# A change to a kernel

A Trainium2 kernel in raw Bass for eight cores. Each change is traced through the code before it is run; then its result is given, and at the end why.

## The inputs

From the reference program:

~~~python
kernel_name = 'mk_seq_postln_d1_jaxref_r8_c134c4'
~~~

The reference program's inputs, by name, type and shape, before any split over the cores:

~~~text
L0_attn_x: float32 [4, 512, 256]
L0_attn_w_q: float32 [256, 2048]
L0_attn_b_q: float32 [2048]
L0_attn_w_down: float32 [256, 64]
L0_attn_b_down: float32 [64]
L0_attn_w_up: float32 [64, 1024]
L0_attn_b_up: float32 [1024]
L0_attn_w_o: float32 [2048, 256]
L0_attn_b_o: float32 [256]
L0_attn_qn_w: float32 [128]
L0_attn_kn_w: float32 [128]
L0_attn_gate_w: float32 [16, 128, 128]
L0_attn_gate_b: float32 [16, 128]
L0_ffn_w1: float32 [1024, 256]
L0_ffn_b1: float32 [1024]
L0_ffn_w2: float32 [256, 1024]
L0_ffn_b2: float32 [256]
~~~

## The kernel

This version passes the check below. Parts that the changes do not touch are left out, as marked.

~~~python
from contextlib import ExitStack
import numpy as np
import concourse.bass as bass
from concourse import mybir
F32 = mybir.dt.float32
F32R = mybir.dt.float32r
BF16 = mybir.dt.bfloat16
ALU = mybir.AluOpType
ACT = mybir.ActivationFunctionType
AX_X = mybir.AxisListType.X
P = 128
B, T, DIM = 4, 512, 256
HEADS, HD = 16, 128
NKV = 4
GROUP = HEADS // NKV
LATENT = 64
TOPK = 64
SEL_DIM = 64
SOFTCAP = 30.0
RMS_EPS = 1e-6
LN_EPS = 1e-5
QUANT_EPS = 1e-8
DFF = 1024
KD = DIM // P
NF = DFF // P
NQ = HEADS * HD
NK = NKV * HD
CORES = 8
STRIDE = CORES // B
TQ = T // STRIDE
NT = T // P
NQT = TQ // P
STEP = P // STRIDE
PIECE = [TQ - STEP * kt for kt in range(NT)]
GAP = STEP
HALF = 6 * STEP
CW = 2 * HALF
COL = [HALF + GAP + STEP, GAP, GAP + PIECE[1], HALF + GAP]
DW = CW - 2 * GAP
DCOL = [c - GAP * (1 + (c >= HALF)) for c in COL]
PAIRED = GROUP
PAIR_COL = [0, 2 * GAP, 2 * (GAP + PIECE[1]), 2 * (GAP + PIECE[1] + PIECE[2])]
BIG = 1.0e5
MASKED = -1.0e30
TAKEN = -3.0e38
ROUNDS = TOPK // 8
SEL_W = [P * STRIDE * (j + 1) for j in range(NQT)]
SEL_AT = [0, SEL_W[0]]
ORDER = [64 * a + 2 * i + c for a in range(2) for c in range(2) for i in range(32)]
PARTNER = [64 * a + 2 * i + 1 - c for a in range(2) for c in range(2) for i in range(32)]
C_EYE, C_CAUSAL = 0, P
C_OFFDIAG = C_CAUSAL + P * STRIDE
C_END = C_OFFDIAG + P * STRIDE
UNITS = [("q0",), ("K", 0), ("Q", (1, 2, 3), 0), ("Q", (1, 2, 3), 1)]
for _g in range(1, NKV):
    UNITS += [("K", _g)] + [("Q", tuple(range(GROUP * _g, GROUP * _g + GROUP)), j) for j in range(NQT)]
NU = len(UNITS)
DIRECT = 2
ROTATED_DVE = {0, 1, 7, 8, 9, 10, 11, 12}
SUM_DVE = {1}
SCALED_COPY = {2, 3, 4, 5}
LATE_SCALES = {0: 6, 7: 12}
SCALE_DVE = {1, *LATE_SCALES.values()}
SPLIT_UNIT = UNITS.index(("K", 1))
QS_SLOTS = 6
LOOK = 4
LATE_ROTATIONS = {1: 7, 2: 8, 3: 9, 4: 10, 5: 11, 6: 12}
GATED_FIRST = {4, 5}
LATE_TURNS = {1: 6, 2: 7, 3: 8, 4: 9, 6: 10, 7: 11, 8: 12}
WARM = 6
BRIDGE = 6
TAIL_BRIDGE = 12
def unit_width(i):
    u = UNITS[i]
    return NQT if u[0] == "q0" else NT if u[0] == "K" else len(u[1])
def unit_of_head(h):
    g = h // GROUP
    return 1 if h == 0 else 3 if g == 0 else 3 * g + 3
def slope(h):
    start = 2.0 ** (-2.0 ** (-(np.log2(HEADS) - 3)))
    return float(start * start ** h)
# ... lines 82 to 101 left out
def layer_program(nc, x_down, x_wq, rows, w_up, w_o, gate_w, w1, w2, small, norm_w, table, dist, trig, out):
    with ExitStack() as ctx:
        def sb(name, shape, dt=F32):
            return ctx.enter_context(nc.sbuf_tensor(name, shape, dt))
        def sem(name):
            return ctx.enter_context(nc.semaphore(name))
# ... lines 108 to 119 left out
        V = sb("V_and_twos", [P, NT, NKV, HD + 1])
# ... lines 121 to 126 left out
        D = sb("distance", [P, DW])
# ... lines 128 to 132 left out
        yq = sb("y_rows", [P, 2, NQT, HD])
        yn = sb("y_T", [P, 2, TQ])
        gt = sb("gate_tanh", [P, 2, TQ])
        yg = sb("y_gated", [P, 2, TQ])
        NB = NQ + 2 * DIM
        BC, UPC = NB // P, 2 * NK // P
# ... lines 139 to 142 left out
        NSMALL = HEADS + 1 + NF
# ... lines 144 to 146 left out
        rstd = sb("rstd", [P, NU, 4])
        mhalf = sb("minus_half", [P, 4])
        den = sb("recip_den", [P, 2, NQT])
        top8 = sb("top8", [P, NQT, 8])
        with ExitStack() as early:
            qs = early.enter_context(nc.sbuf_tensor("unrotated", [P, QS_SLOTS, 4 * HD], F32))
            qn = early.enter_context(nc.sbuf_tensor("rotated", [P, 2, 4 * HD], F32))
        w12q = sb("ternary_weights", [P, 2, KD * DFF], F32R)
        HSLOTS, FFN_LAG = 4, 4
        CHUNK = 512
        CHUNKS = KD * DFF // CHUNK
        hr = sb("h_hi_lo", [P, HSLOTS, 2, TQ], F32R)
        stats = sb("bn_stats", [P, 2, NQT, 6])
        mv = sb("mean_var", [P, 2, NQT, 2])
        lnv = sb("ln_var", [P, 2, NQT])
        shift = sb("ln_shift", [P, 1])
        lnr = sb("ln_rstd", [P, 2, NQT])
        wsum = sb("w_abs_sums", [P, 4])
        wscale = sb("w_half_scale", [P, 4])
# ... lines 166 to 174 left out
        ident = con[:, C_EYE:C_CAUSAL]
        gb, bd, b1s = cols[:, 0:HEADS], cols[:, HEADS:HEADS + 1], cols[:, HEADS + 1:HEADS + 1 + NF]
        th_flat = th[:, :, :].rearrange("p s c -> p (s c)")
        trig_in = th_flat[:, 0:(NT + NQT) * HD].rearrange("p (c n h) -> p c n h", c=2, n=NT + NQT)
# ... lines 179 to 186 left out
        KEY_COS, KEY_SIN, ROW_COS, ROW_SIN = 0, NT, 2 * NT, 2 * NT + NQT
        ps = ctx.enter_context(nc.psum_tensor("psum", [P, 8, 512], F32))
        s_ps = ps[:, 0:2, :].rearrange("p a b -> p (a b)")[:, 0:CW]
        UNIT_BANKS = (7, 3, 2)
        v_ps = ps[:, 4, :]
        mask_ps = (ps[:, 4, :].bitcast(BF16), ps[:, 6, :].bitcast(BF16))
        Y_BANKS = (4, 2)
        yT_ps = ps[:, 5, 0:TQ]
        Z_ALONE = max(LATE_TURNS) + 1
        pair_ps = (ps[:, 3, :], ps[:, 0:2, :].rearrange("p a b -> p (a b)"))
        o_ps = ps[:, 7, :]
        H_BANKS = (2, 3, 6, 5)
        f_ps = (ps[:, 4, 0:DIM], ps[:, 7, 0:DIM])
        COMPARED_AT = {8: 0, 10: 2, 11: 4, 14: 6}
        TERNARY_AT = {9: (0, 1), 11: (2, 3), 13: (4,), 14: (5,), 15: (6,), 16: (7,)}
        WEIGHT_SUMS = (3, 5, 7, 9)
        MEAN_AT, MEAN_COL = (6, 10), NQT * (HD + 1)
        def turn_bank(i):
            return 5 if i in (0, 2, 4) else 6
        def turn_before(i):
            return {0: 0, 1: 0, 2: 1, 3: 2, 4: 3, 5: 4}.get(i, i)
# ... lines 208 to 247 left out
        sin_done = [sem(f"sin_done{i}") for i in range(NU)]
        added = [sem(f"added{i}") for i in range(NU)]
        scaled = [sem(f"scaled{i}") for i in range(NU)]
        turned = sem("turned")
        kq_lo = sem("kq_lo")
        kq_ready = sem("kq_ready")
        v_mm = sem("v_mm")
        v_ready = sem("v_ready")
        sel_mm = sem("sel_mm")
        sel_ready = [sem(f"sel_ready{j}") for j in range(NQT)]
        topk_link = [sem(f"topk_link{j}") for j in range(NQT)]
        nsel_done = sem("nsel_done")
        mask_turned = sem("mask_turned")
        D_done = sem("D_done")
        scores_mm = sem("scores_mm")
        capped = sem("capped")
        biased_done = sem("biased_done")
        probs_done = sem("probs_done")
        pv_done = sem("pv_done")
        rden_link = sem("rden_link")
        yq_done = sem("yq_done")
        yt_done = sem("yt_done")
        yn_done = sem("yn_done")
        gate_mm = sem("gate_mm")
        gt_done = sem("gt_done")
        yg_done = sem("yg_done")
        out_mm = sem("out_mm")
        fabs_done = sem("fabs_done")
        fscale_link = sem("fscale_link")
        compared_here = sem("compared_here")
        compared = sem("compared")
        ternary_done = sem("ternary_done")
        st1_link = sem("st1_link")
        lnv_done = sem("lnv_done")
        lnr_done = sem("lnr_done")
        x1_done = [sem(f"x1_done{j}") for j in range(NQT)]
        x1t_done = sem("x1t_done")
        xh_done = sem("xh_done")
        xl_done = sem("xl_done")
        h_mm = sem("h_mm")
        h_done = sem("h_done")
        hhi_done = sem("hhi_done")
        hlo_done = sem("hlo_done")
        f2_mm = sem("f2_mm")
        st2_link = sem("st2_link")
        joined = sem("joined")
        shift_done = sem("shift_done")
        y_done = [sem(f"y_done{j}") for j in range(NQT)]
        block = ctx.enter_context(nc.Block())
        def blocks(ap):
            return ap.rearrange("p (n d) -> p n d", d=HD)
        def live(ap):
            return ap.rearrange("p (a k c) -> p a k c", a=2, c=STEP)[:, :, GAP // STEP:, :]
        def capped_head(s):
            return th[:, s // 2 % 2, :].rearrange("p (k a c) -> p k a c", a=2, c=STEP)[:, :, s % 2, :]
        def halves(ap):
            return ap.rearrange("p (a k) c -> p a k c", a=2)
        def query_col(kt, q):
            return COL[kt] + q - STEP * kt
        def z_psum(s):
            return ps[:, 6, 0:TQ] if s >= Z_ALONE else ps[:, 5, TQ:2 * TQ]
        def unit_psum(i):
            return ps[:, UNIT_BANKS[i % 3], 0:HD * unit_width(i)]
        def unit_source(i):
            return unit_psum(i) if i < DIRECT else qs[:, (i - DIRECT) % QS_SLOTS, 0:HD * unit_width(i)]
        def unit_turned(i):
            src = ps[:, turn_bank(i), 0:HD * unit_width(i)]
            if UNITS[i][0] in ("q0", "K"):
                return src
            return blocks(src) if UNITS[i][1][0] < PAIRED else src.rearrange("p (n c) -> p n c", n=GROUP // 2)
        def unit_dest(i, part=0):
            u = UNITS[i]
            if u[0] == "q0":
                return qT[:, 0, :]
            if u[0] == "K":
                return kT[:, :] if u[1] == 0 else kTs[:, u[1] - 1, part, :]
            if u[1][0] < PAIRED:
                return qT[:, u[1][0]:u[1][0] + len(u[1]), P * u[2]:P * (u[2] + 1)]
            return qTs[:, u[1][0] // GROUP - 1, :, part, 2 * P * u[2]:2 * P * (u[2] + 1)]
        def unit_table(i, which):
            kind = UNITS[i][0]
            n = unit_width(i)
            if kind == "K":
                return rope[:, (KEY_COS, KEY_SIN)[which]:(KEY_COS, KEY_SIN)[which] + NT, :]
            at = (ROW_COS, ROW_SIN)[which]
            if kind == "q0":
                return rope[:, at:at + NQT, :]
            return rope[:, at + UNITS[i][2], :].unsqueeze(1).broadcast_to([P, n, HD])
        def half_blocks(ap, c):
            return ap.rearrange("p n (a c i) -> p n a c i", a=2, c=2)[:, :, :, c, :]
        def rotated_cos(eng, ops, i):
            n = unit_width(i)
            if i < DIRECT:
                eng.wait_ge(squared, i + 1)
            else:
                eng.wait_ge(copied, i - DIRECT + 1)
            if i >= 2:
                eng.wait_ge(added[i - 2], 1)
            eng.wait_ge(key_tables if UNITS[i][0] == "K" else row_tables, 4)
            ops.tensor_tensor(blocks(rot[:, i % 2, 0, 0:HD * n]), blocks(unit_source(i)), unit_table(i, 0),
                              ALU.mult).then_inc(cos_done[i], 1)
        def rotated_sin(eng, ops, i):
            n = unit_width(i)
            if i < DIRECT:
                eng.wait_ge(squared, i + 1)
            else:
                eng.wait_ge(copied, i - DIRECT + 1)
            if i >= 2:
                eng.wait_ge(added[i - 2], 1)
            eng.wait_ge(key_tables if UNITS[i][0] == "K" else row_tables, 4)
            for c in range(2):
                ops.tensor_tensor(half_blocks(blocks(rot[:, i % 2, 1, 0:HD * n]), c), half_blocks(blocks(unit_source(i)), 1 - c),
                                  half_blocks(unit_table(i, 1), c), ALU.mult).then_inc(sin_done[i], 1)
        def rotated_sum(eng, ops, i):
            n = unit_width(i)
            eng.wait_ge(cos_done[i], 1)
            eng.wait_ge(sin_done[i], 2)
            if i >= 2:
                eng.wait_ge(turned, i - 1)
            s = qn[:, i % 2, 0:HD * n]
            ops.tensor_tensor(s, rot[:, i % 2, 0, 0:HD * n], rot[:, i % 2, 1, 0:HD * n], ALU.add).then_inc(added[i], 1)
        def unit_scaled(eng, ops, i):
            n = unit_width(i)
            s = qn[:, i % 2, 0:HD * n]
            eng.wait_ge(added[i], 1)
            eng.wait_ge(rstd_done, i + 1)
            ops.tensor_tensor(blocks(s), blocks(s), rstd[:, i, 0:n].unsqueeze(2).broadcast_to([P, n, HD]),
                              ALU.mult).then_inc(scaled[i], 1)
        WQ_HEADS = [1, 3, 4, 4, 4]
        WQ_AT = [KD * HD * sum(WQ_HEADS[:i]) for i in range(6)]
        def wq_piece(i):
            return wq[:, WQ_AT[i]:WQ_AT[i + 1]].rearrange("p (k n) -> p k n", k=KD)
# ... lines 380 to 410 left out
        def _(pe):
            def mm(o, lhsT, rhs, start, stop):
                return pe.matmul(o, lhsT, rhs, start=start, stop=stop, skip_group_check=True)
            def warm_up():
                pe.wait_ge(setup_dve, 1)
                for _ in range(WARM):
                    mm(ps[:, 5, 0:P], ones[:], ones[:], True, True)
            def latent():
                for k in range(KD):
                    pe.wait_ge(xk_in[k], 16)
                    m = mm(v_ps, wdn[:, k, :], xkT[:, k, :], k == 0, k == KD - 1)
                m.then_inc(lat_mm, 1)
            def project(i, half=None):
# ... lines 424 to 429 left out
                if u[0] == "K":
# ... lines 431 to 439 left out
                    for j in range(NT):
                        t = slice(P * j, P * (j + 1))
                        mm(o[:, t], latA[:, t], wA[:, w], True, False)
                        m = mm(o[:, t], latB[:, t], wB[:, w], False, True)
                else:
                    piece = 0 if u[0] == "q0" else 1 + u[1][0] // GROUP
                    pe.wait_ge(wq_in[piece], 16)
                    n = 1 if u[0] == "q0" else len(u[1])
                    first = 0 if u[0] == "q0" else HD * u[1][0]
                    for a, j in enumerate(range(NQT) if u[0] == "q0" else (u[2],)):
                        oj = o[:, HD * n * a:HD * n * (a + 1)]
                        for k in range(KD) if half is None else (half,):
                            mm(oj, xqT[:, k, P * j:P * (j + 1)], wq_piece(piece)[:, k, :], k == 0, False)
                        if half == 0:
# ... lines 454 to 458 left out
            def values_of(j):
                if j == 0:
                    pe.wait_ge(wup_lo_rest, 1)
                pe.wait_ge(v_ready, j)
                mm(v_ps, latA[:, P * j:P * (j + 1)], wA[:, NK:2 * NK], True, False)
                mm(v_ps, latB[:, P * j:P * (j + 1)], wB[:, NK:2 * NK], False, True).then_inc(v_mm, 1)
            def turn(i):
                pe.wait_ge(added[i] if i in SCALED_COPY else scaled[i], 1)
                if i == 0:
                    pe.wait_ge(con_in, 16)
# ... lines 469 to 473 left out
                for n in range(unit_width(i)):
                    if UNITS[i][0] == "Q" and i > SPLIT_UNIT:
                        pair = ps[:, turn_bank(i), 2 * HD * (n // 2):2 * HD * (n // 2 + 1)]
                        o = pair.rearrange("p (b a c) -> p b a c", a=2, c=STEP)[:, :, n % 2, :]
                    else:
                        o = ps[:, turn_bank(i), HD * n:HD * (n + 1)]
                    m = pe.transpose(o, qn[:, i % 2, HD * n:HD * (n + 1)], ident)
                m.then_inc(turned, 1)
            def selection_scores(j):
                if j == 0:
                    pe.wait_ge(kq_ready, 2)
                mm(ps[:, j, 0:SEL_W[j]], qT[0:SEL_DIM, 0, P * j:P * (j + 1)], kT[0:SEL_DIM, 0:SEL_W[j]], True, True).then_inc(sel_mm, 1)
            def scores(s):
                pe.wait_ge(kq_ready, unit_of_head(s) + 1)
                if s == 0:
                    for j in range(NQT):
                        pe.wait_ge(sel_ready[j], j + 1)
                pe.wait_ge(capped, s)
                for kt in range(NT):
                    m = mm(s_ps[:, COL[kt]:COL[kt] + PIECE[kt]], kT[:, P * kt:P * (kt + 1)], qT[:, s, STEP * kt:TQ], True, True)
                m.then_inc(scores_mm, 1)
            def pair_scores(s):
                g, n = s // GROUP - 1, s % GROUP // 2
                pe.wait_ge(kq_ready, unit_of_head(s) + 1)
                pe.wait_ge(kq_lo, unit_of_head(s) + 1 - SPLIT_UNIT)
                if s == PAIRED:
                    pe.wait_ge(copied, NU - 2 - DIRECT)
                pe.wait_ge(capped, s)
                for kt in range(NT):
                    o = pair_ps[min(kt, 1)][:, PAIR_COL[kt]:PAIR_COL[kt] + 2 * PIECE[kt]]
                    passes = ((0, 0), (0, 1), (1, 0))
                    for a, (k_part, q_part) in enumerate(passes):
                        m = mm(o, kTs[:, g, k_part, P * kt:P * (kt + 1)], qTs[:, g, n, q_part, 2 * STEP * kt:2 * TQ],
                               a == 0, a == len(passes) - 1)
                m.then_inc(scores_mm, 2)
            def turn_mask(j):
                pe.wait_ge(nsel_done, j + 1)
                if j == 0:
                    pe.wait_ge(v_ready, NT)
                else:
                    pe.wait_ge(kq_ready, 4)
                for kt in range(SEL_W[j] // P):
                    m = pe.transpose(mask_ps[j][:, P * kt:P * (kt + 1)], nsel[:, SEL_AT[j] + P * kt:SEL_AT[j] + P * (kt + 1)], identb[:])
                m.then_inc(mask_turned, 1)
            def values(s):
                g = s // GROUP
                pe.wait_ge(probs_done, s + 1)
                if s == 0:
                    pe.wait_ge(D_done, NQT)
                    pe.wait_ge(v_ready, NT)
                if s == 1:
                    pe.wait_ge(copied, NU - 1 - DIRECT)
                pe.wait_ge(yq_done, s - 1 if s >= 1 else 0)
                for j in range(NQT):
                    o = ps[:, Y_BANKS[s % 2], (HD + 1) * j:(HD + 1) * (j + 1)]
                    last = STRIDE * (j + 1) - 1
                    for kt in range(last + 1):
                        q = query_col(kt, P * j)
                        m = mm(o, pr[:, s % 2, q:q + P], V[:, kt, g, :], kt == 0, kt == last)
                for i in range(2):
                    if s == MEAN_AT[i]:
                        pe.wait_ge(fabs_done, 2 * i + 2)
                        for n in range(2):
                            m = mm(ps[:, Y_BANKS[s % 2], MEAN_COL:MEAN_COL + 1], ones[:], wsum[:, 2 * i + n:2 * i + n + 1], n == 0, n == 1)
                m.then_inc(pv_done, 1)
            def turn_y(s):
                pe.wait_ge(yq_done, s + 1)
                if s == 0:
                    pe.wait_ge(kq_lo, 1)
                pe.wait_ge(gt_done, min(s, Z_ALONE))
                pe.wait_ge(yn_done, s)
                for j in range(NQT):
                    m = pe.transpose(yT_ps[:, P * j:P * (j + 1)], yq[:, s % 2, j, :], ident)
                m.then_inc(yt_done, 1)
            def gate(s):
                if s == 0:
                    pe.wait_ge(gw_in, 16)
                pe.wait_ge(yn_done, s + 1)
                pe.wait_ge(gt_done, s)
                mm(z_psum(s), gw[:, s, :], yn[:, s % 2, :], True, True).then_inc(gate_mm, 1)
            def output(s):
                if s == 0:
                    pe.wait_ge(wo_in, 16)
                    pe.wait_ge(layer_bias_in, 32)
                    pe.wait_ge(copied, NU - DIRECT)
                    mm(o_ps.rearrange("p (j d) -> p j d", j=NQT), onesr[:],
                       brow[:, 0:DIM].unsqueeze(1).broadcast_to([2, NQT, DIM]), True, False)
                pe.wait_ge(yg_done, s + 1)
                for j in range(NQT):
                    m = mm(o_ps[:, DIM * j:DIM * (j + 1)], yg[:, s % 2, P * j:P * (j + 1)], wo[:, s, :], False, s == HEADS - 1)
                m.then_inc(out_mm, 1)
            def residual():
                pe.wait_ge(res_in, 16)
                for j in range(NQT):
                    mm(o_ps[:, DIM * j:DIM * (j + 1)], ident, res[:, j, :], False, False)
            warm_up()
            latent()
            for _ in range(BRIDGE):
                mm(ps[:, 5, 0:P], ones[:], ones[:], True, True)
            project(0)
            project(1)
            project(2)
            project(3)
            values_of(0)
            turn(0)
            turn(1)
            project(4)
            selection_scores(0)
            selection_scores(1)
            values_of(1)
            project(5)
            values_of(2)
            turn(2)
            project(6)
            scores(0)
            values_of(3)
            turn(3)
            project(7)
            scores(1)
            project(8)
            scores(2)
            turn(4)
            project(9)
            project(10)
            project(11, 0)
            turn_mask(0)
            turn_mask(1)
            project(11, 1)
            scores(3)
            turn(5)
            for s in range(HEADS + 2):
                if s == 1:
                    turn(LATE_TURNS[s])
                if 1 <= s <= HEADS:
                    turn_y(s - 1)
                if s < HEADS:
                    values(s)
                if s == 0:
                    project(12)
                if s == HEADS:
                    residual()
# ... lines 615 to 625 left out
            def turn_x1():
                for j in range(NQT):
                    pe.wait_ge(x1_done[j], 1)
                    for k in range(KD):
                        m = pe.transpose(ps[:, k, P * j:P * (j + 1)], x1[:, j, P * k:P * (k + 1)], ident)
                        if j == NQT - 1:
                            m.then_inc(x1t_done, 1)
# ... lines 633 to 661 left out
        def _(act):
            def measure(i):
                act.wait_ge(projected, i + 1)
                if i >= 2:
                    act.wait_ge(squared, i - 1)
                for n in range(unit_width(i)):
                    m = nc.scalar.activation(sq[:, i % 2, HD * n:HD * (n + 1)], unit_psum(i)[:, HD * n:HD * (n + 1)], ACT.Square,
                                             accum_out=ssq[:, i, n:n + 1])
                m.then_inc(squared, 1)
            def copy_unit(i):
                if i - DIRECT >= QS_SLOTS:
                    act.wait_ge(cos_done[i - QS_SLOTS], 1)
                    act.wait_ge(sin_done[i - QS_SLOTS], 2)
                if i in SCALED_COPY:
                    act.wait_ge(rstd_done, i + 1)
                    for n in range(unit_width(i)):
                        o = slice(HD * n, HD * (n + 1))
                        m = nc.scalar.activation(unit_source(i)[:, o], unit_psum(i)[:, o], ACT.Identity, scale=rstd[:, i, n:n + 1])
                else:
                    act.wait_ge(squared, i + 1)
                    m = nc.scalar.activation(unit_source(i), unit_psum(i), ACT.Copy)
                m.then_inc(copied, 1)
            def store_unit(i):
                act.wait_ge(turned, i + 1)
                nc.scalar.activation(unit_dest(i), unit_turned(i), ACT.Copy).then_inc(kq_ready, 1)
            def store_values(j):
                act.wait_ge(v_mm, j + 1)
                nc.scalar.activation(V[:, j, :, 0:HD], blocks(v_ps), ACT.Copy).then_inc(v_ready, 1)
            def softcap(s):
                act.wait_ge(scores_mm, s + 1)
                if s == 0:
                    act.wait_ge(key_tables, 4)
                    act.wait_ge(row_tables, 4)
                nc.scalar.activation(halves(capped_head(s)), live(s_ps), ACT.Tanh, scale=1.0 / (SOFTCAP * HD ** 0.5)).then_inc(capped, 1)
            def softcap_pair(s, part):
                slot, rest = th[:, s // 2 % 2, :], 2 * DCOL[0]
                if part == 0:
                    act.wait_ge(scores_mm, s + 2)
                    act.wait_ge(probs_done, s + 2 - LOOK)
                    nc.scalar.activation(slot[:, 0:rest], pair_ps[1][:, PAIR_COL[1]:PAIR_COL[1] + rest], ACT.Tanh, scale=1.0 / (SOFTCAP * HD ** 0.5))
                else:
                    nc.scalar.activation(slot[:, rest:], pair_ps[0], ACT.Tanh, scale=1.0 / (SOFTCAP * HD ** 0.5)).then_inc(capped, 2)
            def exps(s):
                act.wait_ge(biased_done, s + 1)
                if s == 0:
                    act.wait_ge(setup_pool, 2)
                if s >= 2:
                    act.wait_ge(pv_done, s - 1)
                nc.scalar.activation(live(pr[:, s % 2, :]), halves(capped_head(s)), ACT.Exp, scale=SOFTCAP).then_inc(probs_done, 1)
            def store_y(s):
                act.wait_ge(yt_done, s + 1)
                if s >= 2:
                    act.wait_ge(gate_mm, s - 1)
                    act.wait_ge(yg_done, s - 1)
                nc.scalar.activation(yn[:, s % 2, :], yT_ps, ACT.Copy).then_inc(yn_done, 1)
            def gate_tanh(s):
                act.wait_ge(gate_mm, s + 1)
                if s == 0:
                    act.wait_ge(gb_halved, 1)
                if s >= 2:
                    act.wait_ge(yg_done, s - 1)
                nc.scalar.activation(gt[:, s % 2, :], z_psum(s), ACT.Tanh, bias=gb[:, s:s + 1]).then_inc(gt_done, 1)
            def weight_sum(n):
                i, o = n // 2, slice(KD * DFF // 2 * (n % 2), KD * DFF // 2 * (n % 2 + 1))
                if n % 2 == 0:
                    act.wait_ge(w1_in if i == 0 else w2_in, 16)
                if n == 0:
                    act.wait_ge(projected, NU)
                act.wait_ge(fabs_done, n)
                nc.scalar.activation(abs_out[:, 0:KD * DFF // 2], wraw[:, i, o], ACT.Abs, accum_out=wsum[:, n:n + 1]).then_inc(fabs_done, 1)
            act.dma_start(cols[:], small).then_inc(cols_in, 16)
            act.dma_start(nw, norm_w.partition_broadcast(P)).then_inc(nw_loaded, 16)
            act.dma_start(xwq[:, 0:KD * TQ + WQ_AT[1]], x_wq[:, 0:KD * TQ + WQ_AT[1]]).then_inc(wq_in[0], 16)
            act.wait_ge(cols_in, 16)
            nc.scalar.mul(gb, gb, 0.5).then_inc(gb_halved, 1)
            act.wait_ge(lat_mm, 1)
            nc.scalar.activation(latA[:, :], v_ps, ACT.Identity, bias=bd).then_inc(lat_hi, 1)
            act.wait_ge(lat_hi, 2)
            nc.scalar.activation(latB[0:LATENT, :], latA[0:LATENT, :].bitcast(F32), ACT.Copy).then_inc(latB_done, 1)
            act.wait_ge(wup_in, 16)
            nc.scalar.activation(wA[:, HD:], wup[:, HD:], ACT.Copy).then_inc(wup_hi_rest, 1)
            measure(0)
            measure(1)
            measure(2)
            measure(3)
            store_unit(0)
            store_unit(1)
            copy_unit(2)
            store_values(0)
            measure(4)
            copy_unit(3)
            store_values(1)
            measure(5)
            copy_unit(4)
            store_values(2)
            store_unit(2)
            measure(6)
            store_values(3)
            softcap(0)
            store_unit(3)
            copy_unit(5)
            measure(7)
            softcap(1)
            copy_unit(6)
            copy_unit(7)
            softcap(2)
            store_unit(4)
            measure(8)
            copy_unit(8)
            measure(9)
            copy_unit(9)
            measure(10)
            copy_unit(10)
            exps(0)
            softcap(3)
            exps(1)
            store_unit(5)
            measure(11)
            copy_unit(11)
            for s in range(HEADS + 2):
                if s == 1:
                    store_unit(LATE_TURNS[s])
                if 1 <= s <= HEADS:
# ... lines 785 to 804 left out
            for f in range(NF):
                act.wait_ge(h_mm, f + 1)
                if f >= HSLOTS:
                    act.wait_ge(hlo_done, f - HSLOTS + 1)
                nc.scalar.activation(hf[:, f % HSLOTS, :], ps[:, H_BANKS[f % HSLOTS], 0:TQ], ACT.Gelu, bias=b1s[:, f:f + 1]).then_inc(h_done, 1)
            act.wait_ge(shift_done, 1)
            nc.scalar.activation(y[:, 1, :], f_ps[1], ACT.Identity, bias=shift[:], scale=lnr[:, 1, 1:2]).then_inc(y_done[1], 1)
        @block.vector
        def _(dve):
# ... lines 814 to 821 left out
            def table_rows(at, first, n, w, done):
                pairs = trig_in[:, w % 2, first:first + n, :].rearrange("p n (a i) -> p n a i", a=2)
                weights = nw[:, HD * w:HD * (w + 1)].rearrange("p (a c i) -> p a c i", a=2, c=2)
                table_ = rope[:, at:at + n, :].rearrange("p n (a c i) -> p n a c i", a=2, c=2)
                for c in range(2):
                    nc.vector.tensor_tensor(table_[:, :, :, c, :], pairs, weights[:, :, c, :].unsqueeze(1).broadcast_to([P, n, 2, HD // 4]),
                                            ALU.mult).then_inc(done, 1)
            dve.wait_ge(nw_loaded, 16)
            for w in (1, 3):
                first = nw[:, HD * w:HD * (w + 1)].rearrange("p (a c i) -> p a c i", a=2, c=2)[:, :, 0, :]
                nc.vector.tensor_scalar(first, first, -1.0, None, ALU.mult).then_inc(nw_signed, 1)
            dve.wait_ge(nw_signed, 2)
            dve.wait_ge(trig_loaded, 16)
# ... lines 835 to 837 left out
            nc.vector.scalar_tensor_tensor(latA[LATENT:P, :], v_ps[LATENT:P, :], bd[LATENT:P, :], latA[LATENT:P, :].bitcast(F32),
                                           ALU.add, ALU.subtract).then_inc(lat_lo, 1)
            dve.wait_ge(wup_in, 16)
            nc.vector.tensor_copy(wA[:, 0:HD], wup[:, 0:HD]).then_inc(wup_hi, 1)
# ... lines 842 to 854 left out
            def store_selection(j):
                dve.wait_ge(sel_mm, j + 1)
                at, w = SEL_AT[j], P * STRIDE
                if j:
                    nc.vector.tensor_copy(work[:, at:at + w * j], ps[:, j, 0:w * j]).then_inc(sel_ready[j], 1)
                nc.vector.tensor_tensor(work[:, at + w * j:at + w * (j + 1)], ps[:, j, w * j:w * (j + 1)],
                                        con[:, C_CAUSAL:C_OFFDIAG], ALU.add).then_inc(sel_ready[j], 1)
            def taken(j, r):
                v = work[:, SEL_AT[j]:SEL_AT[j] + SEL_W[j]]
                if r == 0:
                    dve.wait_ge(sel_ready[j], j + 1)
                else:
                    dve.wait_ge(topk_link[j], r)
                if r % 2 == 0:
                    nc.vector.max(top8[:, j, :], v).then_inc(topk_link[j], 1)
                else:
                    nc.vector.match_replace(v, top8[:, j, :], v, TAKEN).then_inc(topk_link[j], 1)
            def not_selected(j):
                dve.wait_ge(topk_link[j], 2 * ROUNDS)
                nc.vector.tensor_scalar(nsel[:, SEL_AT[j]:SEL_AT[j] + SEL_W[j]], work[:, SEL_AT[j]:SEL_AT[j] + SEL_W[j]], 0.5 * TAKEN, None,
                                        ALU.is_gt).then_inc(topk_link[j], 1)
            def own_kept(j):
                dve.wait_ge(topk_link[j], 2 * ROUNDS + 1)
                if j == 0:
                    dve.wait_ge(offdiag_in, 16)
                own = nsel[:, SEL_AT[j] + SEL_W[j] - P * STRIDE:SEL_AT[j] + SEL_W[j]]
                nc.vector.tensor_tensor(own, own, con[:, C_OFFDIAG:C_END], ALU.mult).then_inc(nsel_done, 1)
            def distances(j):
                dve.wait_ge(mask_turned, j + 1)
                if j == 0:
                    dve.wait_ge(D_in, 16)
                for kt in range(SEL_W[j] // P):
                    q0 = max(P * j, STEP * kt)
                    o = slice(DCOL[kt] + q0 - STEP * kt, DCOL[kt] + P * (j + 1) - STEP * kt)
                    m = nc.vector.scalar_tensor_tensor(D[:, o], mask_ps[j][:, P * kt + q0 - P * j:P * (kt + 1)], BIG,
                                                       D[:, o], ALU.mult, ALU.add)
                m.then_inc(D_done, 1)
            def biased(s):
                dve.wait_ge(capped, s + 1)
                if s == 0:
                    dve.wait_ge(D_done, NQT)
                v = capped_head(s)
                nc.vector.scalar_tensor_tensor(v, D[:].rearrange("p (k c) -> p k c", c=STEP), -slope(s) / SOFTCAP, v, ALU.mult, ALU.add).then_inc(biased_done, 1)
            def lower_part(i):
                dve.wait_ge(kq_ready, i + 1)
                nc.vector.tensor_tensor(unit_dest(i, 1), unit_turned(i), unit_dest(i).bitcast(F32), ALU.subtract).then_inc(kq_lo, 1)
            def half_scale(i):
                half, minus_half = wscale[:, i:i + 1], wscale[:, 2 + i:3 + i]
                mean = ps[:, Y_BANKS[MEAN_AT[i] % 2], MEAN_COL:MEAN_COL + 1]
                nc.vector.tensor_scalar(half, mean, 1.0 / (DFF * DIM), QUANT_EPS, ALU.mult, ALU.max).then_inc(fscale_link, 1)
                dve.wait_ge(fscale_link, 3 * i + 1)
                nc.vector.tensor_scalar(minus_half, half, -0.5, None, ALU.mult).then_inc(fscale_link, 1)
                nc.vector.tensor_scalar(half, half, 0.5, None, ALU.mult).then_inc(fscale_link, 1)
            def ternary(c):
                i, o = c // CHUNKS, slice(CHUNK * (c % CHUNKS), CHUNK * (c % CHUNKS + 1))
                if c % 2 == 0:
                    dve.wait_ge(compared, c // 2 + 1)
                else:
                    if c == 1:
                        dve.wait_ge(cos_done[NU - 1], 1)
                        dve.wait_ge(sin_done[NU - 1], 2)
                    dve.wait_ge(ternary_done, c - 1)
                    nc.vector.tensor_scalar(below[:, 1, :], wraw[:, i, o], wscale[:, 2 + i:3 + i], None, ALU.is_lt).then_inc(compared_here, 1)
                    dve.wait_ge(compared_here, c // 2 + 1)
                nc.vector.scalar_tensor_tensor(w12q[:, i, o], wraw[:, i, o], wscale[:, i:i + 1], below[:, c % 2, :], ALU.is_gt,
                                               ALU.subtract).then_inc(ternary_done, 1)
            def normalise(s):
                dve.wait_ge(pv_done, s + 1)
                yp = ps[:, Y_BANKS[s % 2], 0:NQT * (HD + 1)].rearrange("p (j d) -> p j d", j=NQT)
                for i in range(2):
                    if s == MEAN_AT[i]:
                        half_scale(i)
                nc.vector.reciprocal(den[:, s % 2, :], yp[:, :, HD]).then_inc(rden_link, 1)
                dve.wait_ge(rden_link, s + 1)
                if s >= 2:
                    dve.wait_ge(yt_done, s - 1)
                nc.vector.tensor_tensor(yq[:, s % 2], yp[:, :, 0:HD], den[:, s % 2, :].unsqueeze(2).broadcast_to([P, NQT, HD]),
                                        ALU.mult).then_inc(yq_done, 1)
            def gated(s):
                dve.wait_ge(gt_done, s + 1)
                if s >= 2:
                    dve.wait_ge(out_mm, s - 1)
                nc.vector.scalar_tensor_tensor(yg[:, s % 2, :], gt[:, s % 2, :], 1.0, yn[:, s % 2, :], ALU.add, ALU.mult).then_inc(yg_done, 1)
            store_selection(0)
            taken(0, 0)
            taken(0, 1)
            store_selection(1)
            for r in range(2 * ROUNDS):
                taken(1, r)
                if r + 2 < 2 * ROUNDS:
                    taken(0, r + 2)
                elif r + 2 == 2 * ROUNDS:
                    not_selected(0)
                else:
                    own_kept(0)
            not_selected(1)
            own_kept(1)
            for j in range(NQT):
                distances(j)
            biased(0)
            biased(1)
            lower_part(SPLIT_UNIT)
            for s in range(HEADS + 2):
                new_pair = s + 2 in range(PAIRED, HEADS, 2)
                if s + 2 < HEADS and not new_pair:
                    biased(s + 2)
                if s == 0:
                    lower_part(SPLIT_UNIT + 1)
                if s == 1:
                    lower_part(LATE_TURNS[s])
                if s == 0:
                    unit_scaled(dve, nc.vector, LATE_SCALES[s])
                if s < HEADS:
                    normalise(s)
                if new_pair:
                    biased(s + 2)
                if s > 0 and s in LATE_SCALES:
                    unit_scaled(dve, nc.vector, LATE_SCALES[s])
                if s in GATED_FIRST:
                    gated(s - 1)
                early_turn = s in LATE_TURNS and LATE_TURNS[s] == unit_of_head(s + LOOK)
                if s > 1 and early_turn:
                    lower_part(LATE_TURNS[s])
                if s in LATE_ROTATIONS:
                    rotated_cos(dve, nc.vector, LATE_ROTATIONS[s])
                    rotated_sin(dve, nc.vector, LATE_ROTATIONS[s])
                if 1 <= s <= HEADS and s not in GATED_FIRST:
                    gated(s - 1)
                for c in TERNARY_AT.get(s, ()):
                    ternary(c)
                if s > 1 and s in LATE_TURNS and not early_turn:
                    lower_part(LATE_TURNS[s])
            def deviations(n, link):
                for j in range(NQT):
                    dve.wait_ge(link, j + 1)
                    nc.vector.bn_aggr(mv[:, n, j, :], stats[:, n, j, :]).then_inc(joined, 1)
                dve.wait_ge(joined, NQT * (n + 1))
                nc.vector.tensor_scalar(lnv[:, n, :], mv[:, n, :, 1], LN_EPS, None, ALU.add).then_inc(lnv_done, 1)
                dve.wait_ge(lnr_done, n + 1)
            def normalised(n, v, j, out, done):
                nc.vector.tensor_scalar(out, v, mv[:, n, j, 0:1], lnr[:, n, j:j + 1], ALU.subtract, ALU.mult).then_inc(done, 1)
            def statistics(n, v, j, link):
                nc.vector.bn_stats(stats[:, n, j, :], v).then_inc(link, 1)
            dve.wait_ge(out_mm, HEADS)
# ... lines 999 to 1007 left out
            for f in range(NF):
                dve.wait_ge(h_done, f + 1)
                if f >= HSLOTS:
                    dve.wait_ge(f2_mm, NQT * (f - HSLOTS + 1))
                hi, lo = hr[:, f % HSLOTS, 0, :], hr[:, f % HSLOTS, 1, :]
                nc.vector.tensor_copy(hi, hf[:, f % HSLOTS, :]).then_inc(hhi_done, 1)
                dve.wait_ge(hhi_done, f + 1)
                nc.vector.tensor_tensor(lo, hf[:, f % HSLOTS, :], hi.bitcast(F32), ALU.subtract).then_inc(hlo_done, 1)
            for j in range(NQT):
                dve.wait_ge(f2_mm, NQT * (NF - 1) + j + 1)
                statistics(1, f_ps[j], j, st2_link)
            deviations(1, st2_link)
            nc.vector.scalar_tensor_tensor(shift[:], mv[:, 1, 1, 0:1], -1.0, lnr[:, 1, 1:2], ALU.mult, ALU.mult).then_inc(shift_done, 1)
            normalised(1, f_ps[0], 0, y[:, 0, :], y_done[0])
        @block.gpsimd
        def _(pool):
            nc.gpsimd.memset(mhalf[:], -0.5).then_inc(setup_pool, 1)
            nc.gpsimd.memset(pr[:, :, :], 0.0).then_inc(setup_pool, 1)
            pool.wait_ge(setup_pool, 1)
            def root(i):
                n = unit_width(i)
                pool.wait_ge(squared, i + 1)
                nc.gpsimd.tensor_scalar(msq[:, i, 0:n], ssq[:, i, 0:n], 1.0 / HD, RMS_EPS, ALU.mult, ALU.add).then_inc(msq_done, 1)
                pool.wait_ge(msq_done, i + 1)
                nc.gpsimd.tensor_tensor(rstd[:, i, 0:n], msq[:, i, 0:n], mhalf[:, 0:n], ALU.pow).then_inc(rstd_done, 1)
            def rotation(i):
                if i not in ROTATED_DVE:
                    rotated_cos(pool, nc.gpsimd, i)
                    rotated_sin(pool, nc.gpsimd, i)
                if i not in SUM_DVE:
                    rotated_sum(pool, nc.gpsimd, i)
                if i not in SCALED_COPY and i not in SCALE_DVE:
                    unit_scaled(pool, nc.gpsimd, i)
            def ternary_below(c):
                i, o = c // CHUNKS, slice(CHUNK * (c % CHUNKS), CHUNK * (c % CHUNKS + 1))
                if c == 0:
                    pool.wait_ge(cos_done[NU - 1], 1)
                    pool.wait_ge(sin_done[NU - 1], 2)
                    pool.wait_ge(turned, NU)
                if c % CHUNKS == 0:
                    pool.wait_ge(fscale_link, 3 * i + 3)
                if c >= 2:
                    pool.wait_ge(ternary_done, c - 1)
                nc.gpsimd.tensor_scalar(below[:, 0, :], wraw[:, i, o], wscale[:, 2 + i:3 + i], None, ALU.is_lt).then_inc(compared, 1)
            root(0)
            root(1)
            rotation(0)
            root(2)
            for i in range(2, 7):
                root(i + 1)
                rotation(i)
            for i in range(8, NU):
                root(i)
            late = {s: i for i, s in zip(range(7, NU), LATE_ROTATIONS)}
            for s in range(1, HEADS + 1):
                if s in late:
                    rotation(late[s])
                if s in COMPARED_AT:
                    ternary_below(COMPARED_AT[s])
            for n in range(2):
                pool.wait_ge(lnv_done, n + 1)
                nc.gpsimd.tensor_tensor(lnr[:, n, :], lnv[:, n, :], mhalf[:, 0:NQT], ALU.pow).then_inc(lnr_done, 1)
def kernel(**inputs):
    import concourse.bacc as bacc
    from concourse.bass_utils import run_bass_kernel_spmd
    a = {k[3:]: np.asarray(v) for k, v in inputs.items()}
    order, partner = np.array(ORDER), np.array(PARTNER)
    def by_head(v, n):
        h = v[..., :n * HD].reshape(*v.shape[:-1], n, HD)[..., order]
        return np.concatenate([h.reshape(*v.shape[:-1], n * HD), v[..., n * HD:]], -1)
    def by_partition(v):
        return v.reshape(-1, P, v.shape[-1]).transpose(1, 0, 2)
    qn, kn = a["attn_qn_w"], a["attn_kn_w"]
    w_q = by_partition(by_head(a["attn_w_q"], HEADS))
    cuts = np.cumsum([0, 1, 3, 4, 4, 4]) * HD
    w_q = np.concatenate([w_q[:, :, m:n].reshape(P, -1) for m, n in zip(cuts, cuts[1:])], 1)
    w_down = by_partition(a["attn_w_down"])
    w_down = np.concatenate([w_down, w_down], 2)
    shared = {
        "w_up": by_head(np.concatenate([a["attn_w_up"]] * 2), NKV),
        "w_o": by_partition(a["attn_w_o"]),
        "gate_w": a["attn_gate_w"].transpose(1, 0, 2),
        "w1": by_partition(a["ffn_w1"].T).reshape(P, -1),
        "w2": by_partition(a["ffn_w2"].T).reshape(P, -1),
        "small": np.concatenate([a["attn_gate_b"].T, np.concatenate([a["attn_b_down"]] * 2)[:, None], a["ffn_b1"].reshape(NF, P).T,
                                 *(v.reshape(P, -1) for v in (by_head(a["attn_b_q"], HEADS), np.concatenate([a["attn_b_o"], a["ffn_b2"]]),
                                                                by_head(a["attn_b_up"], NKV)))], 1),
        "norm_w": np.concatenate([qn[order], qn[partner], kn[order], kn[partner]]),
    }
    x = a["attn_x"]
    maps = []
    for c in range(CORES):
        b, r = divmod(c, STRIDE)
        own = x[b, r::STRIDE]
        table, dist, trig = constants(r)
        arrays = {"x_down": np.concatenate([by_partition(x[b].T), w_down], 2).reshape(P, -1),
                  "x_wq": np.concatenate([by_partition(own.T).reshape(P, -1), w_q], 1),
                  "rows": by_partition(own), **shared, "table": table, "dist": dist, "trig": trig}
        maps.append({f"in_{k}": np.ascontiguousarray(v) for k, v in arrays.items()})
    nc = bacc.Bacc("TRN2", target_bir_lowering=False, num_devices=1)
    args = [nc.dram_tensor(k, v.shape, mybir.dt.from_np(v.dtype), kind="ExternalInput").ap() for k, v in maps[0].items()]
    out = nc.dram_tensor("out", (TQ, DIM), F32, kind="ExternalOutput").ap()
    layer_program(nc, *args, out)
    r = run_bass_kernel_spmd(nc, maps, core_ids=list(range(CORES)))
    y = np.empty((B, T, DIM), np.float32)
    for c in range(CORES):
        y[c // STRIDE, c % STRIDE::STRIDE] = r.results[c]["out"]
    return y
~~~

## The check

Each version is built for the chip and then run in the instruction-level simulator with its race detector on. The run must end, and the outputs must be finite and agree with the reference within bounds. A version can fail by a data race, a semaphore race, a deadlock, NaN or inf, wrong values, a read of memory that it has not written, or a refusal by the build. The simulator fills memory that was never written with NaN and refuses most reads of bytes that still belong to an earlier tile.

## Change 1, to the kernel above

~~~diff
--- before.py
+++ after.py
@@ -1066,7 +1066,7 @@
                     ternary_below(COMPARED_AT[s])
             for n in range(2):
                 pool.wait_ge(lnv_done, n + 1)
-                nc.gpsimd.tensor_tensor(lnr[:, n, :], lnv[:, n, :], mhalf[:, 0:NQT], ALU.pow).then_inc(lnr_done, 1)
+                nc.gpsimd.tensor_scalar(lnr[:, n, :], lnv[:, n, :], 0.0, -0.5, ALU.add, ALU.pow).then_inc(lnr_done, 1)
 def kernel(**inputs):
     import concourse.bacc as bacc
     from concourse.bass_utils import run_bass_kernel_spmd
~~~

### Trace

1. The diff has one hunk, in the `block.gpsimd` tail loop `for n in range(2)`. The instruction `tensor_tensor(lnr[:, n, :], lnv[:, n, :], mhalf[:, 0:NQT], ALU.pow)` becomes `tensor_scalar(lnr[:, n, :], lnv[:, n, :], 0.0, -0.5, ALU.add, ALU.pow)`. It touches `lnr` and `lnv`, both `[P, 2, NQT]` F32 in SBUF, drops a read of `mhalf`, and keeps the wait on `lnv_done` and the increment of `lnr_done`. No PSUM bank, pool tag or shape changes.

2. Values. NQT = TQ // P = 256 // 128 = 2, so each trip handles a `[128, 2]` operand. The old form computes lnv ** mhalf, and `nc.gpsimd.memset(mhalf[:], -0.5)` makes the exponent -0.5. The new form computes (lnv + 0.0) ** -0.5. Is the operand order of the second operation the same? In `tensor_scalar(half, mean, 1.0 / (DFF * DIM), QUANT_EPS, ALU.mult, ALU.max)` and in `root`, `tensor_scalar(msq..., ssq..., 1.0 / HD, RMS_EPS, ALU.mult, ALU.add)`, the form is (in op0 s1) op1 s2. For pow that gives base = stream and exponent = scalar, matching the old order of in0 pow in1. Reversed operands would give (-0.5) ** lnv, a NaN for fractional lnv; the argument order with no reverse flag speaks against that.

3. Is the base positive? VectorE writes `nc.vector.tensor_scalar(lnv[:, n, :], mv[:, n, :, 1], LN_EPS, None, ALU.add)`, a variance plus 1e-5, so the base is at least about 1e-5. Adding 0.0 leaves every positive fp32 unchanged. The result is at most about 316 and finite.

4. Legality on GpSimd. Both operands are in SBUF, so the no-PSUM rule is untouched. Two-operation `tensor_scalar` with immediates already runs on this engine in `root`, and `ALU.pow` already runs there in `tensor_tensor`. The pairing of pow as the second operation of a Pool `tensor_scalar` does not appear elsewhere in the printed lines. Immediates are fp32 and lnv is F32, so dtypes agree. Is pow available in that instruction's operation set? The Trainium skill does not say; its account of the Q7 cores describes each instruction as a software loop found through a function-pointer table. This remains a residual doubt, with no printed line against it.

5. Synchronisation, trip n = 0. VectorE issues `bn_aggr` for two j values, waits `joined` >= 2, writes lnv[:, 0, :] and increments `lnv_done` to 1. Pool waits `lnv_done` >= 1, writes lnr[:, 0, :] and increments `lnr_done` to 1. `deviations` ends with `dve.wait_ge(lnr_done, n + 1)`, that is 1. Trip n = 1: `joined` >= 4, `lnv_done` = 2, Pool writes lnr[:, 1, :], `lnr_done` = 2, VectorE waits 2. There is one increment per trip, by one engine, as before.

6. Readers of lnr. `normalised` on VectorE follows `deviations` and its wait. ScalarE's last line uses `scale=lnr[:, 1, 1:2]` after `act.wait_ge(shift_done, 1)`, and `shift` is written after VectorE has waited `lnr_done` >= 2. The order is Pool write, VectorE wait, VectorE increment, ScalarE read. The changed instruction still carries `.then_inc(lnr_done, 1)`, so completion is signalled by the producing engine instruction.

7. The removed read. Does dropping `mhalf` here leave a wait or a writer without its partner? `root` still reads `mhalf[:, 0:n]` in `tensor_tensor(rstd..., ALU.pow)`, so the buffer, its memset, and `pool.wait_ge(setup_pool, 1)` all stay in use. No wait was tied to the removed read in the tail loop.

8. Neighbours on Pool. The instruction before trip 0 is the last `ternary_below`, COMPARED_AT[14] = 6, which reads `wraw` and `wscale` and writes `below`. None of these is lnv or lnr by name. Cross-core staleness, the GpSimd warning that successive Pool instructions are not a barrier between Q7 cores, does not bite: lnv comes from VectorE behind a wait, and each partition's output depends only on its own partition. Trips 0 and 1 write disjoint columns.

9. Port and precision effects. The new form has one SBUF input instead of two, which removes a read stream; contention with VectorE on the shared pair affects time, not values. If pow is evaluated the same way for both forms, results agree to rounding. The old exponent -0.5 is exact in fp32 and so is the immediate.

10. Weighing. The riskiest point is the new pairing add-then-pow with immediates on Pool, where a build refusal is the only plausible failure; the semaphore chain is closed by `dve.wait_ge(lnr_done, n + 1)` and the values by `mhalf` holding -0.5. The forecast is that the version passes, with a small remaining chance that the build refuses pow in this instruction.

Verdict before the run: it passes the check (chance of passing: 83 in 100).

### Result

The version was refused by the build.

~~~text
AssertionError: tensor_scalar on nc.gpsimd: op0=add and op1=pow must each be one of bypass, add, subtract, mult, max, min, is_equal, is_gt, is_ge, is_le, is_lt, the Pool engine's TENSOR_SCALAR op set (neuron-cc: NCC_IXCG966 "Instruction engine check failed (Pool)"; a bit-vector op pair is a Vector-engine-only form there, NCC_IBIR766). not_equal and the bit-vector ops run on nc.vector.tensor_scalar; divide, pow, mod and abs_max on neither engine's tensor_scalar
  line 1110, in kernel: layer_program(nc, *args, out)
  line 1022, in layer_program: @block.gpsimd
  line 1069, in _: nc.gpsimd.tensor_scalar(lnr[:, n, :], lnv[:, n, :], 0.0, -0.5, ALU.add, ALU.pow).then_inc(lnr_done, 1)
~~~

## Why change 1 failed

Another version passed the same check. Against the failing version:

~~~diff
--- before.py
+++ after.py
@@ -306,6 +306,8 @@
             return COL[kt] + q - STEP * kt
         def z_psum(s):
             return ps[:, 6, 0:TQ] if s >= Z_ALONE else ps[:, 5, TQ:2 * TQ]
+        def gate_value(s):
+            return z_psum(s) if s >= Z_ALONE else gt[:, s % 2, :]
         def unit_psum(i):
             return ps[:, UNIT_BANKS[i % 3], 0:HD * unit_width(i)]
         def unit_source(i):
@@ -550,6 +552,8 @@
                     pe.wait_ge(gw_in, 16)
                 pe.wait_ge(yn_done, s + 1)
                 pe.wait_ge(gt_done, s)
+                if s > Z_ALONE:
+                    pe.wait_ge(yg_done, s)
                 mm(z_psum(s), gw[:, s, :], yn[:, s % 2, :], True, True).then_inc(gate_mm, 1)
             def output(s):
                 if s == 0:
@@ -720,7 +724,7 @@
                     act.wait_ge(gb_halved, 1)
                 if s >= 2:
                     act.wait_ge(yg_done, s - 1)
-                nc.scalar.activation(gt[:, s % 2, :], z_psum(s), ACT.Tanh, bias=gb[:, s:s + 1]).then_inc(gt_done, 1)
+                nc.scalar.activation(gate_value(s), z_psum(s), ACT.Tanh, bias=gb[:, s:s + 1]).then_inc(gt_done, 1)
             def weight_sum(n):
                 i, o = n // 2, slice(KD * DFF // 2 * (n % 2), KD * DFF // 2 * (n % 2 + 1))
                 if n % 2 == 0:
@@ -934,7 +938,7 @@
                 dve.wait_ge(gt_done, s + 1)
                 if s >= 2:
                     dve.wait_ge(out_mm, s - 1)
-                nc.vector.scalar_tensor_tensor(yg[:, s % 2, :], gt[:, s % 2, :], 1.0, yn[:, s % 2, :], ALU.add, ALU.mult).then_inc(yg_done, 1)
+                nc.vector.scalar_tensor_tensor(yg[:, s % 2, :], gate_value(s), 1.0, yn[:, s % 2, :], ALU.add, ALU.mult).then_inc(yg_done, 1)
             store_selection(0)
             taken(0, 0)
             taken(0, 1)
@@ -1066,7 +1070,7 @@
                     ternary_below(COMPARED_AT[s])
             for n in range(2):
                 pool.wait_ge(lnv_done, n + 1)
-                nc.gpsimd.tensor_scalar(lnr[:, n, :], lnv[:, n, :], 0.0, -0.5, ALU.add, ALU.pow).then_inc(lnr_done, 1)
+                nc.gpsimd.tensor_tensor(lnr[:, n, :], lnv[:, n, :], mhalf[:, 0:NQT], ALU.pow).then_inc(lnr_done, 1)
 def kernel(**inputs):
     import concourse.bacc as bacc
     from concourse.bass_utils import run_bass_kernel_spmd
~~~

The build refuses one instruction: `nc.gpsimd.tensor_scalar(lnr[:, n, :], lnv[:, n, :], 0.0, -0.5, ALU.add, ALU.pow)`. The message states the rule. On `nc.gpsimd`, each op of a `tensor_scalar` must be one of eleven: bypass, add, subtract, mult, max, min, is_equal, is_gt, is_ge, is_le, is_lt. Here `op0=add` is in the set and `op1=pow` is not. The assertion is raised while the `block.gpsimd` body is traced, at the call in the loop `for n in range(2)`. Operands, shapes and semaphores play no part.

The message adds that pow belongs to neither engine's `tensor_scalar`, so VectorE would not have accepted the form either. The original line escaped because it is a different instruction: `tensor_tensor(..., mhalf[:, 0:NQT], ALU.pow)`, with the exponent read from a tile that `nc.gpsimd.memset(mhalf[:], -0.5)` fills. `root` takes its root in the same way: after a `tensor_scalar` with mult and add, a `tensor_tensor` with pow reads the exponent from `mhalf`.

The last hunk of the repair restores that `tensor_tensor`. This removes the refused op pair itself, so it cures the fault rather than silencing the check.

On a chip. The build refuses this version, so no program exists and nothing reaches a chip.

The trace in hindsight. Step 4 went wrong. It reached the right place, noting that the pairing "does not appear elsewhere in the printed lines", then let two separate facts stand for the pair: a two-op `tensor_scalar` is built in `root`, and `ALU.pow` is built there in `tensor_tensor`. Neither shows that pow is legal in `tensor_scalar`. It also leaned on Q7 dispatch being a function-pointer table, which says nothing of what the builder admits. Step 10 named the refusal as the only plausible failure, yet the forecast was a pass.

The printed code held a strong hint. In `root` the two ops of the `tensor_scalar` are taken by mult and add, so pow needs a second instruction in any case; but that instruction is a `tensor_tensor` that reads -0.5 from a constant tile, `mhalf`, and not a `tensor_scalar` with an immediate. A passing kernel that pays for a tile where an immediate would do suggests the immediate form is not available. The op set itself is in no skill page; it comes from the message.

Step 2's argument about operand order concerned a program that was never built. The counts in steps 5 to 7 agree with the code.

To carry over. When a change moves an ALU op from `tensor_tensor` to `tensor_scalar` on GpSimd, check that op against the op set of that very instruction; use of the op in the other instruction proves nothing. A constant tile kept only to feed an exponent is a sign that the immediate form may be refused.
